# A change to a kernel

A Trainium2 kernel in raw Bass. Each change is traced through the code before it is run; then its result is given, and at the end why.

## The inputs

The reference program's inputs, by name, type and shape:

~~~text
L0_attn_x: float32 [4, 512, 1024]
L0_attn_w_qkv: float32 [1536, 1024]
L0_attn_b_qkv: float32 [1536]
L0_attn_w_o: float32 [1024, 1024]
L0_attn_b_o: float32 [1024]
L0_ffn_gate_w: float32 [8, 1024]
L0_ffn_base_w: float32 [1024, 1024]
L0_ffn_base_b: float32 [1024]
L0_ffn_lora_A: float32 [8, 16, 1024]
L0_ffn_lora_B: float32 [8, 1024, 16]
~~~

## The kernel

This version passes the check below. Parts that the changes do not touch are left out, as marked.

~~~python
from contextlib import ExitStack
import concourse.bass as bass
from concourse import mybir
F32 = mybir.dt.float32
F32R = mybir.dt.float32r
ALU = mybir.AluOpType
ACT = mybir.ActivationFunctionType
AX_X = mybir.AxisListType.X
P = 128
D = 1024
KC = D // P
BATCH, SEQ = 4, 512
NT = BATCH * SEQ // P
TT = SEQ // P
HEADS, KV, HD = 32, 8, 32
REP = HEADS // KV
NG = BATCH * KV
EXP, RANK = 8, 16
ER = EXP * RANK
AGW = EXP + ER
FW = AGW + D
EPS = 1e-5
SCALING = 2.0
INV_SQRT_HD = float(HD) ** -0.5
HALF = 512
MASKED = -1.0e30
# ... lines 27 to 32 stand in the diff
QCOLS = 2 * PAIRS * P
VD = KV * HD
QKV = QCOLS + VD
USES = PAIRS + 2
EVACS = 4 * PAIRS + TT
KROWS = 3 * HD
XRING = 3
SLOTS = 4
PIECE = 384
NPIECE = OUT_SPLIT // PIECE
WO_LOADS = 8
WO_LOAD = OUT_SPLIT // WO_LOADS
ROWS = [(0, (0, 1, 2, 3)), (1, (0, 1)), (1, (2, 3))] + [(qb, (h,)) for qb in (2, 3) for h in range(REP)]
NR = len(ROWS)
SCORES = [(kc, qb) for kc in range(TT) for qb in range(kc, TT)]
NS = len(SCORES)
SUMS = 4
FIRST = [SCORES.index((kc, kc)) for kc in range(TT)]
FFN_ORDER = (6, 0, 1, 3, 4, 2, 5, 7)
SPILL = 256
X1 = 3
# ... lines 54 to 60 stand in the diff
             "V0 V1 V2 V3 D".split()]
ROW_BANKS = (0, 1, 2, 7)
SHORT = NG - 3
PRIME_AT, PRIME_STEP = 13, 3
EARLY = (("R", 0), ("R", 1), ("T", 0), ("R", 2))
def ring_units():
    step = [(what[0], int(what[1:] or 0)) for what in ORDER if what[0] in "RT"]
    units = [("R", 0, i, i % 2) for i in range(NR)]
    for n in range(-1, NG):
        order = list(EARLY) + [unit for unit in step if unit not in EARLY] if n == 0 else step
        for at, (kind, i) in enumerate(order):
# ... lines 72 to 80 left out
    at = [u[:3] for u in RING].index(unit)
# ... lines 82 to 87 left out
    return EVACS * b + (4 * i if i <= PAIRS else 4 * PAIRS + 2 * (i - PAIRS))
def sums_by(n):
    return SUMS * n - (1 if n > SHORT else 0)
def wait(eng, sem, value):
    if value > 0:
        eng.wait_ge(sem, value)
def tile_after(b, p):
    if b == 0:
# ... lines 96 to 103 stand in the diff
    v_scratch = nc.dram_tensor("v_scratch", [NT, P, VD], F32).ap()
    att_scratch = nc.dram_tensor("att_scratch", [BATCH, KV, P, SEQ], F32).ap()
    den_scratch = nc.dram_tensor("den_scratch", [BATCH, KV, REP, SEQ], F32).ap()
    inv_scratch = nc.dram_tensor("inv_scratch", [BATCH, KV, REP, SEQ], F32).ap()
    with ExitStack() as ctx:
        arena_bytes, arena_at = 212800, 16512
        ctx.enter_context(nc.sbuf_tensor("arena", [P, arena_bytes], mybir.dt.uint8))
        start = arena_at + 128
        limit = arena_at + arena_bytes
        def sem(name):
            return ctx.enter_context(nc.semaphore(name))
        class Map:
            def __init__(self, at, size=None):
                self.at = at
                self.end = limit if size is None else at + size
            def __call__(self, name, shape, dtype=F32):
                size = mybir.dt.size(dtype)
                for n in shape[1:]:
                    size *= n
                t = nc.alloc_sbuf_tensor_at(name, shape, dtype, offset=self.at)
                self.at += -(-size // 32) * 32
                assert self.at <= self.end, (name, self.at - self.end)
                return t
        m = Map(start)
# ... lines 128 to 133 stand in the diff
        ln_ve = [m(f"ln_ve{j}", [P, 1]) for j in range(LN)]
        ln_mm = [m(f"ln_mm{j}", [P, 1]) for j in range(LN)]
        minus_half = m("minus_half", [P, 1])
        bias_qk = m("bias_qk", [P, 2 * PAIRS])
        bias_v = m("bias_v", [P, VD])
        row_top = [m(f"row_top{j}", [P, REP, TT]) for j in range(2)]
        shift_h = [m(f"shift_h{j}", [REP * TT, P], F32R) for j in range(2)]
        shift_l = [m(f"shift_l{j}", [REP * TT, P], F32R) for j in range(2)]
# ... lines 142 to 147 left out
        e_size = XRING * D * 4
# ... lines 149 to 155 left out
        for j, at in enumerate((c_at, d_at)):
# ... lines 157 to 160 left out
        x_first = [m(f"x_first{j}", [P, D]) for j in range(TT)]
        m = Map(e_at, e_size)
        x_ring = [m(f"x_ring{j}", [P, D]) for j in range(XRING)]
# ... lines 164 to 177 left out
        bo_row = m("bo_row", [P, D])
        bf_row = m("bf_row", [P, D])
# ... lines 180 to 194 left out
        y = m("y", [P, D])
        x1_at = m.at
        att = [m("att0", [P, SEQ])]
        m = Map(x1_at + D * 4, D * 4)
# ... lines 199 to 211 left out
        z = m("z", [P, D])
        x1_last = Map(m.at)("x1_2", [P, D])
        after_x1 = m.at + D * 4
# ... lines 215 to 218 left out
        m = Map(x1_at, 2 * D * 4)
        x1 = [m(f"x1_{j}", [P, D]) for j in range(2)] + [x1_last]
        m = Map(sums_at, 2 * D * 4)
        xt2_h = m("xt2_h", [P, KC, P], F32R)
        xt2_l = m("xt2_l", [P, KC, P], F32R)
        m = Map(v_at, 2 * D * 4)
# ... lines 225 to 227 left out
        before = m("before", [P, EXP, EXP])
# ... lines 229 to 240 left out
        bank = [ctx.enter_context(nc.psum_tensor(f"bank{i}", [P, HALF], F32)) for i in range(8)]
# ... lines 242 to 275 left out
        shift_sb = sem("shift_sb")
# ... lines 277 to 297 left out
        res_loaded = [sem(f"res_loaded{j}") for j in range(X1)]
# ... lines 299 to 306 left out
        xt2_ready = sem("xt2_ready")
        ffn_ps = sem("ffn_ps")
# ... lines 309 to 313 left out
        lora_ps = sem("lora_ps")
        z_step = sem("z_step")
        z_scale = sem("z_scale")
        z_norm = sem("z_norm")
        out_stored = sem("out_stored")
# ... lines 319 to 328 left out
        def pairs_stored(eng, last):
            for j in range(2):
                eng.wait_ge(qk_stored[j], 32 * ((last - j) // 2 + 1))
# ... lines 332 to 334 left out
        def xt_bank(t, h):
            return bank[6 * (t % 2) + h] if t < TT else bank[h]
        def row_bank(n, i):
            return bank[RING_BANK["R", n, i]]
        def inverses(t):
            return (den_first, den_second, den_i)[min(t, 2)]
        def score_bank(n, i):
            return bank[3 + (NS * n + i + 1) % 3]
        def den_bank(n):
            return bank[7] if n >= NG - 2 else bank[6]
        def shift_bank(n):
            return bank[RING_BANK["T", n, 0]]
        @block.sync
        def _(sp):
            def load_first(t):
                sp.dma_start(x_first[t][:], x[t]).then_inc(first_loaded[t], 16)
            def load_wq(c, j):
                cols = slice(WQ_FIRST * j, WQ_FIRST if j == 0 else QKV)
                sp.dma_start(wq_raw[:, c, cols], w_qkv[:, c, cols]).then_inc(wq_loaded[j][c], 16)
            def load_x(t):
                r = (t - TT) % XRING
                wait(sp, xt_ps, t - XRING + 1 if t >= TT + XRING else 0)
# ... lines 357 to 382 left out
            def load_group(n):
# ... lines 384 to 387 left out
                elif n == SLOTS - 1:
# ... lines 389 to 392 left out
                cols = slice(REP * SEQ * (g % 2), REP * SEQ * (g % 2) + REP * SEQ)
# ... lines 394 to 397 left out
                sp.dma_start(q_dst[0:2 * HD, :], q[:, cols]).then_inc(qk_loaded[s], 16)
                sp.dma_start(q_dst[2 * HD:KROWS, :], q[0:HD, cols]).then_inc(qk_loaded[s], 16)
# ... lines 400 to 410 left out
            def load_shift(n):
                s = n % SLOTS
                sp.wait_ge(shift_sb, n + 1)
                for i, part in enumerate((shift_h, shift_l)):
                    dst = q_t[s][KROWS + i:KROWS + i + 1, :, :].bitcast(F32)
                    sp.dma_start(dst, part[n % 2][:].bitcast(F32)).then_inc(shift_loaded[s], 16)
            def load_out(i):
                cols = slice(WO_LOAD * i, WO_LOAD * (i + 1))
                sp.wait_ge(proj_ps, PROJECTED)
                sp.dma_start(wo_raw[:, cols], w_out[:, cols]).then_inc(wo_loaded[i], 16)
# ... lines 421 to 426 left out
            def load_sums(b):
                sp.wait_ge(den_stored, 16 * KV * (b + 1))
                wait(sp, inv_stored, 16 * b)
# ... lines 430 to 433 left out
            for b in range(BATCH):
                for p in range(PAIRS):
                    if b == BATCH - 1 and p == 0:
                        sp.wait_ge(proj_ps, 2 * USES * (BATCH - 1))
                        sp.dma_start(row_mask[:], row_mask_h).then_inc(mask_loaded, 16)
                        for n in range(SLOTS):
                            load_group(n)
                    store_pair(b, p)
                    t = tile_after(b, p)
                    if t is not None and t + XRING < NT:
                        load_x(t + XRING)
# ... lines 445 to 450 stand in the diff
            def load_ffn(c):
                sp.dma_start(wf_raw[c][:], w_ffn[:, c, :]).then_inc(wf_loaded[c], 16)
            def load_att(t):
                b = t // TT
                if t == 0:
                    sp.wait_ge(pv_ps, KV * (BATCH - 1))
                else:
                    sp.wait_ge(at_ready, t)
# ... lines 459 to 462 left out
            def load_inverses(t):
# ... lines 464 to 466 left out
                elif t == 1:
                    sp.wait_ge(row_max, NR * NG)
                    sp.wait_ge(score_ps, NS * (NG - 1))
                elif t == 2:
# ... lines 471 to 477 left out
                    sp.dma_start(dst[HD * h:HD * h + HD, :, :], src.partition_broadcast(HD)).then_inc(inv_loaded, 16)
            def load_res(t):
                if t == 0:
                    sp.wait_ge(att_stored[0], 16 * (NG // 2))
                elif t == 1:
                    sp.wait_ge(den_stored, 16 * NG)
                    sp.wait_ge(att_stored[1], 16 * (NG // 2))
                elif t >= X1:
# ... lines 486 to 492 stand in the diff
                if n >= KV and n % KV == 1:
                    load_sums(n // KV - 1)
                if n >= KV and n % KV == 5:
                    store_inverses(n // KV - 1)
                if n > 0:
                    store_att(n - 1)
                    if n < NG - 1:
# ... lines 500 to 504 left out
                if n == WO_LOADS + 3:
                    sp.dma_start(bf_row[:], b_ffn[0].partition_broadcast(P)).then_inc(late_loaded, 16)
# ... lines 507 to 534 left out
            sp.wait_ge(den_ps, NG)
            load_ffn(5)
            load_ffn(7)
            load_att(2)
            load_inverses(2)
            store_att(NG - 1)
            store_den(NG - 1)
            load_res(1)
# ... lines 543 to 551 stand in the diff
                    load_inverses(t + 2)
# ... lines 553 to 559 stand in the diff
        @block.gpsimd
        def _(pool):
            def scale_and_shift(j, count, before_it):
                nc.gpsimd.tensor_tensor(ln_rs[j][:], ln_ve[j][:], minus_half[:], ALU.pow).then_inc(count, 1)
                pool.wait_ge(count, before_it + 1)
                nc.gpsimd.tensor_tensor(ln_nm[j][:], ln_mm[j][:], ln_rs[j][:], ALU.mult).then_inc(count, 1)
            def scale1(t):
                pool.wait_ge(ln1_step, 5 * t + 5)
                scale_and_shift(t % LN, ln1_norm, 2 * t)
            def rope_pair(b, p):
# ... lines 570 to 576 left out
                nc.gpsimd.tensor_tensor(r[:, 1, 0, :], r[:, 1, 0, :], r[:, 1, 1, :], ALU.add).then_inc(rope_sum, 1)
# ... lines 578 to 585 left out
            for b in range(BATCH):
                for p in range(PAIRS):
                    rope_pair(b, p)
                    t = tile_after(b, p)
                    if t is not None and t + 2 < NT:
                        scale1(t + 2)
            def scale_y(t):
                pool.wait_ge(y_step, 13 * t + 7)
                wait(pool, y_norm, 2 * t)
# ... lines 595 to 601 left out
            def add_keys(n, i, total, a, b):
                pool.wait_ge(prob_ready, NS * n + b + 1)
                if i == 0:
                    wait(pool, den_ps, n - 1)
                elif i == 1:
# ... lines 607 to 610 left out
                first = total if a is None else prob[n % 2][:, a, :, :]
                nc.gpsimd.tensor_tensor(total, first, prob[n % 2][:, b, :, :], ALU.add).then_inc(prob_summed, 1)
            def piece_lo(i):
                cols = slice(PIECE * i, PIECE * (i + 1))
                pool.wait_ge(wo_hi, i + 1)
                nc.gpsimd.tensor_tensor(wo_l[:, cols], wo_raw[:, cols], wo_h[:, cols].bitcast(F32), ALU.subtract
# ... lines 617 to 626 left out
                if n < NG - 1:
                    add_keys(n, 1, total[:, 1, :, :], None, SCORES.index((2, 3)))
                    add_keys(n, 2, total[:, 0, :, :], None, FIRST[2])
                    if n != SHORT:
                        add_keys(n, 3, total[:, 1, :, :], None, FIRST[3])
                if 1 <= n <= NPIECE:
                    piece_lo(n - 1)
            def scale_x1(t):
# ... lines 635 to 641 stand in the diff
                if t > 0:
                    scale_z(t - 1)
                if t + 1 < NT:
                    scale_y(t + 1)
                    scale_x1(t + 1)
        @block.scalar
        def _(act):
            def normalise1(t):
                j = t % LN
                act.wait_ge(ln1_norm, 2 * t + 2)
                nc.scalar.activation(x_in(t)[:], x_in(t)[:], ACT.Identity, bias=ln_nm[j][:], scale=ln_rs[j][:]
                                     ).then_inc(xn_ready, 1)
            def transposed1(t):
                b, tt = t // TT, t % TT
                wait(act, proj_ps, 2 * USES * (b - 1))
                act.wait_ge(xt_ps, t + 1)
                for h in range(2):
                    last = nc.scalar.copy(xt_h[b % 2][:, 4 * h:4 * h + 4, P * tt:P * tt + P],
                                          xt_bank(t, h)[:].rearrange("p (c t) -> p c t", t=P))
                last.then_inc(xt_hi, 1)
            def wq_to_hi(c, j):
                cols = slice(WQ_FIRST * j, WQ_FIRST if j == 0 else QKV)
                act.wait_ge(wq_loaded[j][c], 16)
                nc.scalar.copy(wq_h[:, c, cols], wq_raw[:, c, cols]).then_inc(wq_hi, 1)
# ... lines 666 to 694 left out
            def shift_to_hi(n):
                act.wait_ge(shift_ps, n + 1)
                if n >= 2:
                    act.wait_ge(shift_loaded[(n - 2) % SLOTS], 32 * ((n - 2) // SLOTS + 1))
                nc.scalar.activation(shift_h[n % 2][:], shift_bank(n)[0:REP * TT, 0:P], ACT.Copy, scale=-1.0
                                     ).then_inc(shift_hi, 1)
            for b in range(BATCH):
                for p in range(PAIRS):
                    rope_to_hi(b, p)
                    t = tile_after(b, p)
                    if t is not None:
                        ready_for(t)
                    if b == BATCH - 1 and p == 2:
                        shift_to_hi(0)
            shift_to_hi(1)
            def piece_hi(i):
                cols = slice(PIECE * i, PIECE * (i + 1))
                act.wait_ge(wo_loaded[(PIECE * (i + 1) - 1) // WO_LOAD], 16)
                nc.scalar.copy(wo_h[:, cols], wo_raw[:, cols]).then_inc(wo_hi, 1)
            def exps(n, i):
                if i == 0:
                    if n == 0:
                        act.wait_ge(proj_ps, PROJECTED)
                    wait(act, pv_ps, n - 1)
                    wait(act, den_ps, n - 1)
# ... lines 720 to 724 left out
                nc.scalar.activation(prob[n % 2][:, i, :, :].rearrange("p h q -> p (h q)"),
                                     score_bank(n, i)[:], ACT.Exp, scale=INV_SQRT_HD
                                     ).then_inc(prob_ready, 1)
            def split_att(t):
                act.wait_ge(att_scaled, t + 1)
                wait(act, o_ps, 2 * t)
                nc.scalar.copy(at_h[:], at_raw[:]).then_inc(at_hi, 1)
            def split_ffn(i):
                c = FFN_ORDER[i]
                act.wait_ge(wf_loaded[c], 16)
                nc.scalar.copy(wf_h[c][:], wf_raw[c][:]).then_inc(wf_hi, 1)
            def copy_values(n):
                act.wait_ge(pv_ps, n + 1)
                wait(act, att_stored[n % 2], 16 * (n // 2))
                nc.scalar.copy(att[n % 2][:], bank[6][:]).then_inc(att_ready, 1)
            def copy_sums(n):
                act.wait_ge(den_ps, n + 1)
                wait(act, den_stored, 16 * n)
                nc.scalar.copy(den_sb[:], den_bank(n)[:]).then_inc(den_ready, 1)
            for n in range(NG):
# ... lines 745 to 749 left out
                if n == NG - 2:
                    split_att(0)
                if 0 < n < NG - 1:
                    copy_values(n - 1)
                if 0 < n < NG - 2:
                    shift_to_hi(n + 1)
                exps(n, 3)
                exps(n, 4)
# ... lines 758 to 767 stand in the diff
                    exps(n, i)
                if n == NG - 5:
                    split_ffn(0)
            def normalise_y(t):
                act.wait_ge(y_scale, 4 * t + 2)
                nc.scalar.activation(y[:], y[:], ACT.Identity, bias=ln_nm[0][:], scale=ln_rs[0][:]
                                     ).then_inc(y_norm, 1)
            def normalise_x1(t):
                act.wait_ge(y_scale, 4 * t + 4)
                nc.scalar.activation(y[:], x1[t % X1][:], ACT.Identity, bias=ln_nm[0][:], scale=ln_rs[0][:]
                                     ).then_inc(y_norm, 1)
            def transposed2(t):
                act.wait_ge(xt2_ps, t + 1)
                for h in range(2):
                    nc.scalar.copy(xt2_h[:, 4 * h:4 * h + 4, :].rearrange("p c t -> p (c t)"), bank[2 + h][:]
                                   ).then_inc(xt2_hi, 1)
            def gate(t):
                act.wait_ge(gate_step, 12 * t + 2)
                nc.scalar.activation(gate_e[:], logit[:], ACT.Exp, bias=neg_top[:]).then_inc(gate_exp, 1)
            def low_to_sbuf(t):
                act.wait_ge(low_ps, t + 1)
# ... lines 789 to 807 stand in the diff
            for t in range(NT + 1):
                if t == NT - 1:
                    low_to_sbuf(t - 1)
                if 1 <= t < NT:
                    transposed2(t)
# ... lines 813 to 819 stand in the diff
                    split_att(t + 2)
                if t + 1 < NT:
                    normalise_x1(t + 1)
                if t < NT:
                    gate(t)
        @block.vector
        def _(dve):
            def statistics(src, j, count, before_it):
# ... lines 828 to 836 stand in the diff
            def stats1(t):
                x_wait(dve, t)
                wait(dve, xn_ready, t - LN + 1)
                statistics(x_in(t), t % LN, ln1_step, 5 * t)
            def lo1(t):
                b, tt = t // TT, t % TT
                dve.wait_ge(xt_hi, t + 1)
                for h in range(2):
                    part = (slice(None), slice(4 * h, 4 * h + 4), slice(P * tt, P * tt + P))
                    last = nc.vector.tensor_tensor(
                        xt_l[b % 2][part], xt_bank(t, h)[:].rearrange("p (c t) -> p c t", t=P),
                        xt_h[b % 2][part].bitcast(F32), ALU.subtract)
                last.then_inc(xt_ready, 1)
            def wq_to_lo(c, j):
                cols = slice(WQ_FIRST * j, WQ_FIRST if j == 0 else QKV)
                dve.wait_ge(wq_hi, KC * j + c + 1)
                nc.vector.tensor_tensor(wq_l[:, c, cols], wq_raw[:, c, cols], wq_h[:, c, cols].bitcast(F32),
                                        ALU.subtract).then_inc(wq_ready, 1)
            def rope_half(b, p, i):
# ... lines 856 to 859 left out
                half = bank[2 + 2 * (u % 3) + i]
                bias = bias_qk[:, 2 * p + i:2 * p + i + 1]
                dve.wait_ge(proj_ps, 2 * u + i + 1)
                for j, factor in enumerate((cos_sb, sin_sb) if i == 0 else (sin_sb, cos_sb)):
                    nc.vector.scalar_tensor_tensor(out=r[:, j, i, :], in0=half[:], scalar=bias, in1=factor[:],
                                                   op0=ALU.add, op1=ALU.mult).then_inc(evac, 1)
            def v_bias(t):
# ... lines 867 to 869 left out
                wait(dve, v_stored[t % 2], 16 * (t // 2))
                nc.vector.tensor_tensor(v_out[t % 2][:], bank[2 + 2 * (u % 3) + tt % 2][:, 0:VD], bias_v[:], ALU.add
                                        ).then_inc(evac, 1)
            def maxima(n, i):
# ... lines 874 to 878 left out
                if i == 0:
                    wait(dve, shift_ps, n - 1)
                for at, h in enumerate(heads):
                    row = row_bank(n, i)[:, w * at:w * at + w]
                    last = nc.vector.tensor_tensor_reduce(
                        out=row, in0=row, in1=row_mask[:, SEQ - w:SEQ], scale=1.0, scalar=LOWEST,
                        op0=ALU.add, op1=ALU.max, accum_out=row_top[n % 2][:, h, qb:qb + 1])
                last.then_inc(row_max, 1)
            def shift_lo(n):
                dve.wait_ge(shift_hi, n + 1)
                nc.vector.scalar_tensor_tensor(out=shift_l[n % 2][:], in0=shift_bank(n)[0:REP * TT, 0:P], scalar=-1.0,
                                               in1=shift_h[n % 2][:].bitcast(F32), op0=ALU.mult, op1=ALU.subtract
                                               ).then_inc(shift_sb, 1)
# ... lines 892 to 913 left out
            for b in range(BATCH - 1):
                for p in range(PAIRS):
# ... lines 916 to 918 left out
                    if t is not None:
# ... lines 920 to 947 left out
            def scale_att(t):
                dve.wait_ge(att_loaded, 16 * (t + 1))
                dve.wait_ge(inv_loaded, 16 * REP * (t + 1))
                nc.vector.tensor_tensor(at_raw[:], at_raw[:], inverses(t)[:], ALU.mult
# ... lines 952 to 955 left out
            def project_bias(t, n):
                if n == 0:
                    wait(dve, xt2_ps, t)
                dve.wait_ge(o_ps, 2 * t + n + 1)
                cols = slice(HALF * n, HALF * n + HALF)
                nc.vector.tensor_tensor(y[:, cols], bank[n][:], bo_row[:, cols], ALU.add).then_inc(y_step, 1)
            def y_statistics(t):
                dve.wait_ge(y_step, 13 * t + 2)
                statistics(y, 0, y_step, 13 * t + 2)
            def residual1(t):
                s, r = 13 * t, t % X1
                dve.wait_ge(res_loaded[r], 16 * (t // X1) + 16)
                dve.wait_ge(y_norm, 2 * t + 1)
# ... lines 969 to 976 stand in the diff
                        xt2_l[:, part, :].rearrange("p c t -> p (c t)"), bank[2 + h][:],
                        xt2_h[:, part, :].rearrange("p c t -> p (c t)").bitcast(F32), ALU.subtract
                        ).then_inc(xt2_ready, 1)
            def gate(t):
                s = 12 * t
                def step(ins):
                    ins.then_inc(gate_step, 1)
                dve.wait_ge(ffn_ps, 3 * t + 1)
                step(nc.vector.tensor_copy(logit[:], bank[4][:, 0:EXP]))
# ... lines 986 to 992 left out
                step(nc.vector.tensor_tensor(equal[:], equal[:], before[:], ALU.mult))
                dve.wait_ge(gate_step, s + 5)
                step(nc.vector.tensor_tensor(later[:], later[:], equal[:], ALU.add))
                dve.wait_ge(gate_step, s + 6)
                step(nc.vector.tensor_reduce(rank[:], later[:], AX_X, ALU.add))
                dve.wait_ge(gate_step, s + 7)
                dve.wait_ge(gate_exp, t + 1)
                step(nc.vector.scalar_tensor_tensor(out=gate_w[:], in0=rank[:], scalar=1.5, in1=gate_e[:],
                                                    op0=ALU.is_lt, op1=ALU.mult))
                dve.wait_ge(gate_step, s + 8)
                step(nc.vector.tensor_reduce(gate_s[:], gate_w[:], AX_X, ALU.add))
                dve.wait_ge(gate_step, s + 9)
                step(nc.vector.reciprocal(gate_r[:], gate_s[:]))
                dve.wait_ge(gate_step, s + 10)
                step(nc.vector.tensor_scalar(gate_w[:], gate_w[:], gate_r[:], SCALING, ALU.mult, ALU.mult))
                dve.wait_ge(gate_step, s + 11)
                wait(dve, low_ps, t)
                step(nc.vector.tensor_tensor(low[:], bank[4][:, EXP:AGW].rearrange("p (e r) -> p e r", r=RANK),
                                             gate_w[:].unsqueeze(2).broadcast_to([P, EXP, RANK]), ALU.mult))
            def low_lo(t):
# ... lines 1013 to 1041 stand in the diff
                nc.vector.tensor_tensor(wf_l[c][:], wf_raw[c][:], wf_h[c][:].bitcast(F32), ALU.subtract
                                        ).then_inc(wf_ready, 1)
            def sum_last(n):
                wait(dve, den_ps, n - 1)
                dve.wait_ge(prob_ready, NS * n + SCORES.index((1, 3)) + 1)
                p = prob[n % 2]
                nc.vector.tensor_tensor(key_sum[n % 2][:, 1, :, :], p[:, SCORES.index((0, 3)), :, :],
                                        p[:, SCORES.index((1, 3)), :, :], ALU.add).then_inc(last_summed, 1)
# ... lines 1050 to 1084 left out
            dve.wait_ge(y_scale, 4)
            split_ffn(3)
            split_ffn(4)
            project_bias(1, 0)
            lo2(0)
            split_ffn(5)
            split_ffn(6)
            split_ffn(7)
# ... lines 1093 to 1103 stand in the diff
                if 0 < t < NT - 2:
                    scale_att(t + 2)
                if t + 1 < NT:
                    project_bias(t + 1, 1)
                    y_statistics(t + 1)
# ... lines 1109 to 1115 stand in the diff
                if t == 0:
                    dve.wait_ge(y_scale, 4 * (t + 1) + 4)
                if t + 2 < NT:
                    split_att(t + 2)
                if t == 1:
                    invert_sums(BATCH - 1)
                if t == 0:
                    dve.wait_ge(late_loaded, 16 * (N_LATE + 1))
# ... lines 1124 to 1126 left out
        def _(pe):
# ... lines 1128 to 1132 left out
            def transpose1(t):
# ... lines 1134 to 1136 left out
                for c in range(KC):
                    last = nc.tensor.transpose(xt_bank(t, c // 4)[:, P * (c % 4):P * (c % 4) + P],
                                               x_in(t)[:, P * c:P * c + P], ident[:])
                last.then_inc(xt_ps, 1)
            def project_chunk(b, p, i, c):
                cols = slice(P * (2 * p + i), P * (2 * p + i) + P)
                dst = bank[2 + 2 * ((USES * b + p) % 3) + i]
                return product(dst[:], wq_h[:, c, cols], wq_l[:, c, cols], xt_h[b % 2][:, c, :], xt_l[b % 2][:, c, :],
                               c == 0, c == KC - 1)
            def project_pair(b, p):
# ... lines 1147 to 1149 left out
                wait(pe, evac, evacs(u - 2) if u >= 3 else 0)
                for i in range(2):
                    for c in range(KC):
                        last = project_chunk(b, p, i, c)
                        if c == KC - 1:
                            last.then_inc(proj_ps, 1)
# ... lines 1156 to 1161 left out
            def project_v(b, tt):
# ... lines 1163 to 1165 left out
                rows = slice(P * tt, P * tt + P)
                for c in range(KC):
                    last = product(bank[2 + 2 * (u % 3) + tt % 2][:, 0:VD], xt_h[b % 2][:, c, rows],
                                   xt_l[b % 2][:, c, rows], wq_h[:, c, QCOLS:QKV], wq_l[:, c, QCOLS:QKV],
                                   c == 0, c == KC - 1)
                last.then_inc(proj_ps, 1)
            def ring_free(kind, n, i):
                before_it = ring_before((kind, n, i))
                if before_it is None:
                    wait(pe, evac, EVACS * BATCH if n >= 2 else 0)
                elif before_it[0] == "R":
                    pe.wait_ge(row_max, NR * before_it[1] + before_it[2] + 1)
                else:
                    pe.wait_ge(shift_sb, before_it[1] + 1)
            def row_scores(n, i):
# ... lines 1181 to 1189 left out
                for at, h in enumerate(heads):
                    last = mm(dst[:, w * at:w * at + w], q_t[s][0:KROWS, h, P * qb:P * qb + P], k_t[s][0:KROWS, 0:w],
                              start=(at == 0), stop=True, skip_group_check=True)
                last.then_inc(row_ps, 1)
            def shift_transpose(n):
                pe.wait_ge(row_max, NR * (n + 1))
                ring_free("T", n, 0)
                nc.tensor.transpose(shift_bank(n)[0:REP * TT, 0:P], row_top[n % 2][:].rearrange("p h b -> p (h b)"),
                                    ident[:]).then_inc(shift_ps, 1)
            def scores(n, i):
# ... lines 1200 to 1206 left out
                wait(pe, prob_ready, NS * n + i - 2)
# ... lines 1208 to 1211 left out
            def weigh(n, kc):
                b, g = n // KV, n % KV
                if kc == 0:
                    wait(pe, den_ready, min(n, NG - 2))
# ... lines 1216 to 1218 left out
                first, last_of = FIRST[kc], FIRST[kc] + TT - kc
                pe.wait_ge(prob_ready, NS * n + last_of)
                pe.wait_ge(prob_masked, TT * n + kc + 1)
                for h in range(REP):
                    last = mm(bank[6][HD * h:HD * h + HD, P * kc:SEQ].rearrange("p (b q) -> p b q", q=P),
                              v_sb[b % 2][:, kc, HD * g:HD * g + HD], prob[n % 2][:, first:last_of, h, :],
                              start=(kc == 0), stop=(kc == TT - 1), skip_group_check=True)
                if kc == TT - 1:
                    last.then_inc(pv_ps, 1)
            def denominators(n):
# ... lines 1229 to 1231 left out
                elif n == NG - 2:
                    pe.wait_ge(row_max, NR * NG)
                    pe.wait_ge(shift_sb, NG)
# ... lines 1235 to 1248 left out
                for h in range(REP):
                    dst = den_bank(n)[HD * h:HD * h + HD, :].rearrange("p (b q) -> p b q", q=P)
                    last = mm(dst[:, 1:2, :], ones[:], p[:, FIRST[1]:FIRST[1] + 1, h, :], start=False, stop=True,
# ... lines 1252 to 1257 left out
                if n in (SHORT, NG - 1):
                    for h in range(REP):
                        dst = den_bank(n)[HD * h:HD * h + HD, :].rearrange("p (b q) -> p b q", q=P)
                        last = mm(dst[:, 3:4, :], ones[:], p[:, FIRST[3]:FIRST[3] + 1, h, :], start=False, stop=True,
                                  skip_group_check=True)
                last.then_inc(den_ps, 1)
# ... lines 1264 to 1266 left out
            def half_chunk(c, half):
                cols = slice(SEQ // 2 * half, SEQ // 2 * half + SEQ // 2)
                banks = [bank[2 + j] for j in range(4)]
                weights = [slice(P * j, P * j + P) for j in range(4)]
                pe.wait_ge(wq_hi, c + 1)
                pe.wait_ge(xt_hi, 2 * half + 2)
                for j in range(4):
                    mm(banks[j][:, cols], wq_h[:, c, weights[j]], xt_h[0][:, c, cols], start=(c == 0 and half == 0),
                       stop=False, skip_group_check=True)
                pe.wait_ge(wq_ready, c + 1)
                for j in range(4):
                    mm(banks[j][:, cols], wq_l[:, c, weights[j]], xt_h[0][:, c, cols], start=False, stop=False,
                       skip_group_check=True)
                pe.wait_ge(xt_ready, 2 * half + 2)
                for j in range(4):
                    mm(banks[j][:, cols], wq_h[:, c, weights[j]], xt_l[0][:, c, cols], start=False, stop=False,
# ... lines 1283 to 1291 left out
            for c in range(HALVES, KC):
                pe.wait_ge(wq_ready, c + 1)
                for p in range(2):
                    for i in range(2):
                        last = project_chunk(0, p, i, c)
                        if c == KC - 1:
                            last.then_inc(proj_ps, 1)
# ... lines 1299 to 1325 left out
            def project_out_chunk(t, n, c):
                cols = slice(D * c + HALF * n, D * c + HALF * n + HALF)
                last = product(bank[n][:], at_h[:, c, :], at_l[:, c, :], wo_h[:, cols], wo_l[:, cols], c == 0,
                               c == KC - 1)
                if c == KC - 1:
                    last.then_inc(o_ps, 1)
            def project_out(t, n):
                if n == 0:
                    pe.wait_ge(at_ready, t + 1)
                wait(pe, y_step, 13 * (t - 1) + n + 1)
                for c in range(KC):
                    project_out_chunk(t, n, c)
            def project_first(n, c):
# ... lines 1339 to 1345 stand in the diff
                kind, i = what[0], int(what[1:] or 0)
                if n == 0 and (what in ("S0", "S1") or (kind, i) in EARLY):
                    return
                if kind == "S" and n < NG:
                    scores(n, i)
                if kind == "R" and n + 2 < NG:
                    row_scores(n + 2, i)
                if kind == "T" and n + 1 < NG:
# ... lines 1354 to 1356 left out
                if kind == "D" and n > 0:
                    denominators(n - 1)
                if kind == "O":
                    project_first(n - (NG - 2), i)
            for n in range(NG + 1):
                for what in (ORDER if n < NG - 2 else ORDER_OUT[n - NG + 2]):
                    step2(n, what)
            def transpose2(t):
                pe.wait_ge(y_norm, 2 * t + 2)
                wait(pe, xt2_ready, 2 * t)
                for c in range(KC):
# ... lines 1368 to 1385 stand in the diff
                nc.tensor.transpose(bank[7][:, 0:P], low[:].rearrange("p e r -> p (e r)"), ident[:]).then_inc(low_ps, 1)
# ... lines 1387 to 1393 stand in the diff
                                   False, True)
                    last.then_inc(lora_ps, 1)
            project_out(1, 0)
            transpose2(0)
            project_out(1, 1)
            for t in range(NT):
                if t == NT - 1:
                    transpose_low(t - 1)
# ... lines 1402 to 1404 left out
                    transpose_low(t - 1)
                if 2 <= t + 1 < NT:
                    project_out(t + 1, 0)
                if t > 0:
                    lora(t - 1)
                if 2 <= t + 1 < NT:
                    project_out(t + 1, 1)
                if t < NT - 1:
# ... lines 1413 to 1420 stand in the diff
    import numpy as np
    import concourse.bacc as bacc
    from concourse import mybir as mb
    from concourse.bass_utils import run_bass_kernel_spmd
    order = []
    for p in range(PAIRS):
        for i in range(2):
            heads = [8 * p + h for h in range(8)]
            order.append(np.array([h * HD + 2 * d + i for d in range(HD // 2) for h in heads]))
    order = np.concatenate(order)
# ... lines 1431 to 1434 left out
    w_qkv = by_partition(arr["L0_attn_w_qkv"][np.concatenate([order, v_order])].T)
    w_o = by_partition(arr["L0_attn_w_o"].T).reshape(P, KC * D)
    lora_b = arr["L0_ffn_lora_B"].transpose(0, 2, 1).reshape(ER, D)
    w_ffn = np.concatenate([arr["L0_ffn_gate_w"].T, arr["L0_ffn_lora_A"].reshape(ER, D).T, arr["L0_ffn_base_w"].T], 1)
# ... lines 1439 to 1441 left out
    def table(t):
        return np.ascontiguousarray(np.repeat(t.T, P // (HD // 2), axis=0))
    causal = np.where(np.tril(np.ones((P, P), bool)), 0.0, MASKED).astype(np.float32)
    inputs = {
        "x": np.ascontiguousarray(arr["L0_attn_x"].reshape(NT, P, D)),
        "w_qkv": w_qkv,
        "b_qk": np.ascontiguousarray(arr["L0_attn_b_qkv"][order].reshape(2 * PAIRS, P).T),
# ... lines 1449 to 1461 left out
    out = nc.dram_tensor("out", (NT, P, D), mb.dt.float32, kind="ExternalOutput").ap()
    build(nc, *aps, out)
    result = run_bass_kernel_spmd(nc, [inputs], core_ids=[0])
    return result.results[0]["out"].reshape(BATCH, SEQ, D)
~~~

## The check

Each version is built for the chip and then run in the instruction-level simulator with its race detector on. The run must end, and the outputs must be finite and agree with the reference within bounds. A version can fail by a data race, a semaphore race, a deadlock, NaN or inf, wrong values, a read of memory that it has not written, or a refusal by the build. The simulator fills memory that was never written with NaN and refuses most reads of bytes that still belong to an earlier tile.

## Change 1, to the kernel above

~~~diff
--- before.py
+++ after.py
@@ -27,6 +27,8 @@
 LOWEST = -3.0e38
 OUT_SPLIT = (KC + 1) * D
 FFN_COLS = [(0, AGW + 256), (AGW + 256, 384), (AGW + 640, 384)]
+LAST_COLS = [(0, AGW + 256), (AGW + 256, 512), (AGW + 768, 256)]
+LAST_STATS = [(0, 512), (512, 256), (768, 256)]
 PAIRS = 5
 WQ_FIRST = 4 * P
 HALVES = 4
@@ -54,7 +56,7 @@
 LN = 3
 ORDER = ("S0 R0 R1 S1 S2 V0 V1 V2 V3 R2 T R3 R4 "
          "S3 S4 S5 R5 D S6 R6 R7 S7 R8 S8 S9 R9 R10").split()
-ORDER_OUT = [("S0 S1 S2 V0 V1 V2 V3 S3 S4 S5 D T S6 S7 O0 S8 O1 S9 O2 "
+ORDER_OUT = [("S0 S1 S2 V0 V1 V2 V3 S3 S4 S5 T D S6 S7 O0 S8 O1 S9 O2 "
               "O3 O4 O5 O6 O7").split(),
              ("S0 O0 S1 O1 S2 O2 S3 O3 V0 V1 V2 V3 S4 O4 S5 O5 S6 O6 S7 O7 "
               "S8 S9 D").split(),
@@ -96,8 +98,8 @@
         return TT + p - 1 if p > 0 else None
     t = TT * (b + 1) + p
     return t if p < TT and t < NT else None
-def final_cols(t):
-    return [slice(0, HALF), slice(HALF, D)] if t == NT - 1 else [slice(0, D)]
+def ffn_cols(t):
+    return LAST_COLS if t == NT - 1 else FFN_COLS
 def build(nc, x, w_qkv, b_qk, b_v, w_out, b_o, w_ffn, b_ffn, cos_t, sin_t, ident_h, row_mask_h, before_h, out):
     q_scratch = nc.dram_tensor("q_scratch", [BATCH, PAIRS - 1, 2, 2, P, SEQ], F32).ap()
     k_scratch = nc.dram_tensor("k_scratch", [BATCH, 2, 2, P, SEQ], F32).ap()
@@ -128,6 +130,7 @@
         ident = m("ident", [P, P])
         ones = m("ones", [P, HD])
         ln_st = [m(f"ln_st{j}", [P, 2, 6]) for j in range(LN)]
+        ln_last = m("ln_last", [P, len(LAST_STATS), 6])
         ln_mv = [m(f"ln_mv{j}", [P, 2]) for j in range(LN)]
         ln_rs = [m(f"ln_rs{j}", [P, 1]) for j in range(LN)]
         ln_nm = [m(f"ln_nm{j}", [P, 1]) for j in range(LN)]
@@ -445,6 +448,8 @@
                     if b == BATCH - 1 and p == 3:
                         load_shift(0)
                 for t in range(TT * b, TT * b + TT):
+                    if t == NT - 2:
+                        load_shift(1)
                     store_v(t)
             load_v(0)
             load_out(0)
@@ -486,7 +491,7 @@
                     sp.wait_ge(z_step, 9 * (t - X1) + 9)
                 sp.dma_start(x1[t % X1][:], x[t]).then_inc(res_loaded[t % X1], 16)
             for n in range(NG):
-                if n + 1 < NG:
+                if 0 < n < NG - 1:
                     load_shift(n + 1)
                 if 1 <= n < WO_LOADS:
                     load_out(n)
@@ -543,9 +548,13 @@
             load_res(2)
             load_sums(BATCH - 1)
             def store_out(t):
-                for i, cols in enumerate(final_cols(t)):
-                    sp.wait_ge(z_step, 9 * t + 9 + i)
-                    sp.dma_start(out[t][:, cols], z[:, cols]).then_inc(out_stored, 16)
+                sp.wait_ge(z_step, 9 * t + 9)
+                sp.dma_start(out[t], z[:]).then_inc(out_stored, 16)
+            def store_last(t):
+                sp.wait_ge(z_step, 9 * t + 11)
+                sp.dma_start(out[t][:, HALF:D], z[:, HALF:D]).then_inc(out_stored, 16)
+                sp.wait_ge(z_norm, t + 2)
+                sp.dma_start(out[t][:, 0:HALF], z[:, 0:HALF]).then_inc(out_stored, 16)
             for t in range(NT + 1):
                 if 0 < t < NT - 2:
                     load_att(t + 2)
@@ -553,7 +562,10 @@
                 if t == 2:
                     store_inverses(BATCH - 1)
                 if t > 0:
-                    store_out(t - 1)
+                    if t < NT:
+                        store_out(t - 1)
+                    else:
+                        store_last(t - 1)
                     if t + 2 < NT:
                         load_res(t + 2)
             sp.wait_ge(out_stored, 16 * (NT + 1))
@@ -635,7 +647,7 @@
                 pool.wait_ge(y_step, 13 * t + 13)
                 scale_and_shift(0, y_scale, 4 * t + 2)
             def scale_z(t):
-                pool.wait_ge(z_step, 9 * t + 8)
+                pool.wait_ge(z_step, 9 * t + (9 if t == NT - 1 else 8))
                 scale_and_shift(1, z_scale, 2 * t)
             scale_x1(0)
             for t in range(NT + 1):
@@ -758,10 +770,10 @@
                 if 1 <= n <= NPIECE:
                     piece_hi(n - 1)
                 exps(n, 5)
+                if n == NG - 2:
+                    shift_to_hi(n + 1)
                 if 0 < n < NG - 1:
                     copy_sums(n - 1)
-                    if n == NG - 2:
-                        shift_to_hi(n + 1)
                 elif n > 0:
                     copy_values(n - 1)
                 for i in range(6, NS):
@@ -789,19 +801,23 @@
                 nc.scalar.copy(low_h[:], bank[7][:, 0:P]).then_inc(low_hi, 1)
             def normalise_z(t):
                 act.wait_ge(z_scale, 2 * t + 2)
-                for cols in final_cols(t):
-                    nc.scalar.activation(z[:, cols], z[:, cols], ACT.Identity, bias=ln_nm[1][:],
-                                         scale=ln_rs[1][:]).then_inc(z_norm, 1)
+                nc.scalar.activation(z[:], z[:], ACT.Identity, bias=ln_nm[1][:], scale=ln_rs[1][:]).then_inc(z_norm, 1)
+            def normalise_last(t):
+                act.wait_ge(z_scale, 2 * t + 2)
+                nc.scalar.activation(z[:, HALF:D], z[:, HALF:D], ACT.Identity, bias=ln_nm[1][:], scale=ln_rs[1][:]
+                                     ).then_inc(z_norm, 1)
+                act.wait_ge(z_step, 9 * t + 10)
+                nc.scalar.activation(z[:, 0:HALF], z[:, 0:HALF], ACT.Identity, bias=ln_nm[1][:]).then_inc(z_norm, 1)
             split_att(1)
             split_ffn(2)
             copy_sums(NG - 2)
             normalise_y(0)
             copy_values(NG - 1)
             split_ffn(3)
+            normalise_x1(0)
             split_ffn(4)
-            normalise_x1(0)
+            transposed2(0)
             copy_sums(NG - 1)
-            transposed2(0)
             split_ffn(5)
             split_ffn(6)
             split_ffn(7)
@@ -813,7 +829,10 @@
                 if t > 0:
                     if t != NT - 1:
                         low_to_sbuf(t - 1)
-                    normalise_z(t - 1)
+                    if t < NT:
+                        normalise_z(t - 1)
+                    else:
+                        normalise_last(t - 1)
                 if t + 1 < NT:
                     normalise_y(t + 1)
                 if t + 2 < NT:
@@ -828,9 +847,9 @@
                 for h in range(2):
                     nc.vector.bn_stats(ln_st[j][:, h, :], src[:, HALF * h:HALF * h + HALF]).then_inc(count, 1)
                 moments(j, count, before_it)
-            def moments(j, count, before_it):
+            def moments(j, count, before_it, parts=None):
                 dve.wait_ge(count, before_it + 2)
-                nc.vector.bn_aggr(ln_mv[j][:], ln_st[j][:]).then_inc(count, 1)
+                nc.vector.bn_aggr(ln_mv[j][:], ln_st[j][:] if parts is None else parts).then_inc(count, 1)
                 dve.wait_ge(count, before_it + 3)
                 nc.vector.tensor_scalar(ln_ve[j][:], ln_mv[j][:, 1:2], EPS, None, ALU.add).then_inc(count, 1)
                 nc.vector.tensor_scalar(ln_mm[j][:], ln_mv[j][:, 0:1], -1.0, None, ALU.mult).then_inc(count, 1)
@@ -969,8 +988,8 @@
                 nc.vector.tensor_tensor(x1[r][:], y[:], x1[r][:], ALU.add).then_inc(y_step, 1)
                 dve.wait_ge(y_step, s + 8)
                 statistics(x1[r], 0, y_step, s + 8)
-            def lo2(t):
-                for h in range(2):
+            def lo2(t, halves=(0, 1)):
+                for h in halves:
                     dve.wait_ge(xt2_hi, 2 * t + h + 1)
                     part = slice(4 * h, 4 * h + 4)
                     nc.vector.tensor_tensor(
@@ -1013,29 +1032,46 @@
                 dve.wait_ge(low_hi, t + 1)
                 nc.vector.tensor_tensor(low_l[:], bank[7][:, 0:P], low_h[:].bitcast(F32), ALU.subtract
                                         ).then_inc(low_ready, 1)
-            def ffn_sum(t):
+            def ffn_add(t, b):
+                if b == 0:
+                    wait(dve, out_stored, 16 * t)
+                at, w = ffn_cols(t)[b]
+                lo = max(at, AGW)
+                dve.wait_ge(lora_ps, 3 * t + b + 1)
+                cols = slice(lo - AGW, at + w - AGW)
+                nc.vector.tensor_tensor(z[:, cols], bank[4 + b][:, lo - at:w], bf_row[:, cols], ALU.add
+                                        ).then_inc(z_step, 1)
+            def ffn_sum(t, first=0):
+                for b in range(first, 3):
+                    ffn_add(t, b)
+                dve.wait_ge(z_step, 9 * t + 3)
+                statistics(z, 1, z_step, 9 * t + 3)
+            def last_part(i):
+                at, w = LAST_STATS[i]
+                nc.vector.bn_stats(ln_last[:, i, :], z[:, at:at + w]).then_inc(z_step, 1)
+            def last_sum(t):
                 s = 9 * t
-                wait(dve, out_stored, 16 * t)
-                for b, (at, w) in enumerate(FFN_COLS):
-                    lo = max(at, AGW)
-                    if t == NT - 1 and b == 2:
-                        dve.wait_ge(z_step, s + 2)
-                        nc.vector.bn_stats(ln_st[1][:, 0, :], z[:, 0:HALF]).then_inc(z_step, 1)
-                    dve.wait_ge(lora_ps, 3 * t + b + 1)
-                    cols = slice(lo - AGW, at + w - AGW)
-                    nc.vector.tensor_tensor(z[:, cols], bank[4 + b][:, lo - at:w], bf_row[:, cols], ALU.add
-                                            ).then_inc(z_step, 1)
-                if t == NT - 1:
-                    dve.wait_ge(z_step, s + 4)
-                    nc.vector.bn_stats(ln_st[1][:, 1, :], z[:, HALF:D]).then_inc(z_step, 1)
-                    moments(1, z_step, s + 3)
-                else:
-                    dve.wait_ge(z_step, s + 3)
-                    statistics(z, 1, z_step, s + 3)
+                ffn_add(t, 0)
+                ffn_add(t, 1)
+                dve.wait_ge(z_step, s + 2)
+                last_part(0)
+                last_part(1)
+                ffn_add(t, 2)
+                dve.wait_ge(z_step, s + 5)
+                last_part(2)
+                moments(1, z_step, s + 4, ln_last[:])
             def residual2(t):
-                for i, cols in enumerate(final_cols(t)):
-                    dve.wait_ge(z_norm, t + 1 + i)
-                    nc.vector.tensor_tensor(z[:, cols], z[:, cols], x1[t % X1][:, cols], ALU.add).then_inc(z_step, 1)
+                dve.wait_ge(z_norm, t + 1)
+                nc.vector.tensor_tensor(z[:], z[:], x1[t % X1][:], ALU.add).then_inc(z_step, 1)
+            def last_residual(t):
+                dve.wait_ge(z_scale, 2 * t + 1)
+                low_half, high_half = slice(0, HALF), slice(HALF, D)
+                nc.vector.scalar_tensor_tensor(out=z[:, low_half], in0=z[:, low_half], scalar=ln_rs[1][:],
+                                               in1=x1[t % X1][:, low_half], op0=ALU.mult, op1=ALU.add
+                                               ).then_inc(z_step, 1)
+                dve.wait_ge(z_norm, t + 1)
+                nc.vector.tensor_tensor(z[:, high_half], z[:, high_half], x1[t % X1][:, high_half], ALU.add
+                                        ).then_inc(z_step, 1)
             def split_ffn(i):
                 c = FFN_ORDER[i]
                 dve.wait_ge(wf_hi, i + 1)
@@ -1093,11 +1129,17 @@
             for t in range(NT + 1):
                 if t == NT - 1:
                     low_lo(t - 1)
-                if 1 <= t < NT:
+                    lo2(t, (0,))
+                    ffn_add(t - 1, 0)
+                    lo2(t, (1,))
+                    ffn_sum(t - 1, 1)
+                elif t == NT:
+                    low_lo(t - 1)
+                    last_sum(t - 1)
+                    last_residual(t - 1)
+                elif t > 0:
                     lo2(t)
-                if t > 0:
-                    if t != NT - 1:
-                        low_lo(t - 1)
+                    low_lo(t - 1)
                     ffn_sum(t - 1)
                 if t > 0 and t + 1 < NT:
                     project_bias(t + 1, 0)
@@ -1109,7 +1151,7 @@
                 if t == 0:
                     dve.wait_ge(y_scale, 4 * (t + 1) + 2)
                     scale_att(2)
-                if t > 0:
+                if 0 < t < NT:
                     residual2(t - 1)
                 if t + 1 < NT:
                     residual1(t + 1)
@@ -1339,7 +1381,6 @@
                 if n == 0 and c == 0:
                     pe.wait_ge(at_ready, 1)
                     pe.wait_ge(row_max, NR * NG)
-                    pe.wait_ge(shift_sb, NG)
                     pe.wait_ge(wo_ready, NPIECE)
                 project_out_chunk(0, n, c)
             def step2(n, what):
@@ -1368,18 +1409,24 @@
                     last = nc.tensor.transpose(bank[2 + c // 4][:, P * (c % 4):P * (c % 4) + P],
                                                y[:, P * c:P * c + P], ident[:])
                 last.then_inc(xt2_ps, 1)
-            def ffn(t, blocks=range(3)):
+            def ffn(t, blocks=range(3), chunks=range(KC)):
+                order = range(KC) if t == NT - 1 else FFN_ORDER
                 for b in blocks:
-                    at, w = FFN_COLS[b]
-                    wait(pe, z_step, 9 * (t - 1) + b + 1)
-                    for i, c in enumerate(FFN_ORDER):
-                        if b == 0 and i == 0:
+                    at, w = ffn_cols(t)[b]
+                    if 0 in chunks:
+                        wait(pe, z_step, 9 * (t - 1) + b + 1)
+                    for i in chunks:
+                        c = order[i]
+                        if b == 0 and t == NT - 1 and i % (KC // 2) == 0:
+                            pe.wait_ge(xt2_ready, 2 * t + 1 + i // (KC // 2))
+                        elif b == 0 and i == 0:
                             pe.wait_ge(xt2_ready, 2 * t + 2)
                         if t == 0 and b == 0:
                             pe.wait_ge(wf_ready, i + 1)
                         last = product(bank[4 + b][:, 0:w], xt2_h[:, c, :], xt2_l[:, c, :], wf_h[c][:, at:at + w],
                                        wf_l[c][:, at:at + w], i == 0, False)
-                    last.then_inc(ffn_ps, 1)
+                    if KC - 1 in chunks:
+                        last.then_inc(ffn_ps, 1)
             def transpose_low(t):
                 pe.wait_ge(gate_step, 12 * t + 12)
                 wait(pe, low_ready, t)
@@ -1387,7 +1434,7 @@
             def lora(t, blocks=range(3)):
                 pe.wait_ge(low_ready, t + 1)
                 for b in blocks:
-                    at, w = FFN_COLS[b]
+                    at, w = ffn_cols(t)[b]
                     lo = max(at, AGW)
                     cols = slice(KC * D + lo - AGW, KC * D + at + w - AGW)
                     last = product(bank[4 + b][:, lo - at:w], low_h[:], low_l[:], wo_h[:, cols], wo_l[:, cols],
@@ -1413,8 +1460,9 @@
                     ffn(t)
             ffn(NT - 1, (0, 1))
             transpose_low(NT - 1)
+            ffn(NT - 1, (2,), range(0, 3))
             lora(NT - 1, (0, 1))
-            ffn(NT - 1, (2,))
+            ffn(NT - 1, (2,), range(3, KC))
             lora(NT - 1, (2,))
 def kernel(L0_attn_x, L0_attn_w_qkv, L0_attn_b_qkv, L0_attn_w_o, L0_attn_b_o, L0_ffn_gate_w, L0_ffn_base_w,
            L0_ffn_base_b, L0_ffn_lora_A, L0_ffn_lora_B):
~~~

### Trace

1. Inventory, in diff order.
 - `LAST_COLS`, `LAST_STATS`: new widths for tile 15.
 - `ORDER_OUT[0]`: `T` moves before `D` on PE.
 - `ffn_cols(t)` replaces `final_cols`.
 - `ln_last`: new SBUF [P,3,6].
 - SP: `load_shift(1)` moves before `store_v(14)`; the later loop covers n=1..30.
 - `store_out` becomes whole-tile; `store_last` is new.
 - Pool: `scale_z(15)` waits one more.
 - ACT: `shift_to_hi(31)` precedes `copy_sums(29)`; `normalise_last`; reordered prologue.
 - DVE: `moments` gets `parts`; `lo2` by halves; `ffn_add`, `last_sum`, `last_residual`.
 - DVE loop: new order at t=15 and 16.
 - PE: `pe.wait_ge(shift_sb, NG)` removed; `ffn` takes chunks; `lora` uses the new columns; tail interleaved.

2. Widths. AGW = 8+128 = 136. `LAST_COLS` gives (0,392), (392,512), (904,256), ending at 1160 = FW. Bank 5 takes 512 fp32, exactly 2 KiB; the Trainium skill's PSUM page allows one matmul output of that size. z columns become 0:256, 256:768, 768:1024. `lora` columns run from KC*D to KC*D+1024, inside `OUT_SPLIT`.

3. `z_step` for t=15, s=135. Two adds make s+2; `last_part(0)` reads z[0:512] and `last_part(1)` z[512:768], both covered by `dve.wait_ge(z_step, s + 2)`. They make s+4 and the third add s+5. `last_part(2)` waits for s+5 and makes s+6. `moments(1, z_step, s + 4, ...)` waits for s+6, makes s+7, waits for s+7, then makes s+9. `scale_z(15)` waits for 9*15+9 = s+9. The ordinary tile still has 3+2+1+2+1 = 9, and its pool wait of 8 stands.

4. Is `ln_last` sound? All 18 columns are written by three `bn_stats` before `bn_aggr`. Parts hold 512, 256 and 256 elements, so the merge must weight by count. The Trainium skill does not say how it merges; each record has six words, the same record type as `ln_st`, and nothing printed suggests equal weighting. This leaves a little doubt. It costs 72 bytes, padded to 96; the arena total cannot be formed from printed lines.

5. Tail algebra and order. Pool raises `z_scale` to 31 after `ln_rs[1]` and 32 after `ln_nm[1]`. DVE waits for 2*15+1 = 31 and forms z_low*rs + x1_low, making s+10. ACT waits for 32, normalises the high half (`z_norm` 16), waits for s+10, then adds the bias nm to the low half (`z_norm` 17). Low result: z*rs + x1 + nm, the intended value. DVE waits for `z_norm` 16 before the high add, s+11. Halves are disjoint while both engines run. No cycle arises: ACT's second wait needs only DVE's first instruction, which needs only pool.

6. Stores. `store_last` waits for s+11 for the high half and `z_norm` 17 for the low half. `z_norm` counts 15 whole-tile increments plus 2 = 17. `out_stored`: 15 whole stores plus 2 = 17*16, equal to `16 * (NT + 1)`. `ffn_add(15,0)` waits for 240, which needs all fifteen earlier stores complete, since no sixteenth has been issued. Overwriting z is therefore ordered.

7. DVE at t=15. `low_lo(14)` needs `low_hi` 15; ACT's `low_to_sbuf(14)` is first in its t=15 trip and PE's `transpose_low(14)` first in its own. `lo2(15,(0,))` makes `xt2_ready` 31; `ffn_add(14,0)` waits for `lora_ps` 43, whose PE `lora(14)` needs `low_ready` 15, already posted. Then half 1 makes 32, and `ffn_sum(14,1)` does adds 1 and 2. `residual2(14)` runs for `0 < t < NT`; `last_residual(15)` takes t=16. No wait points forward.

8. PE `ffn(15)`. Block 0 waits for `z_step` 127 (bank 4 evacuated), then `xt2_ready` 31 at i=0 and 32 at i=4. Order is `range(KC)`, so i=0..3 use c=0..3, which half 0 wrote. Block 1 waits for 128, block 2 for 129 at chunk 0. The split `range(0,3)` then `range(3,KC)` has one start at i=0 and one `ffn_ps` increment at the end. Between them `lora` writes banks 4 and 5, so bank 6's open group keeps its bits. `lora(15,(0,1))` needs `low_ready` 16 from `low_lo(15)`, which DVE issues first at t=16; ACT's `low_to_sbuf(15)` is likewise at t=16 because 16 != 15. DVE reads of banks 4 and 5 follow `lora_ps` 46 and 47 while PE is on bank 6. No bank is shared.

9. `load_shift(1)` earlier. SP now waits for `shift_sb` 2 before `store_v(14)`. Question: does `shift_lo(1)` depend on that store? `v_bias(14)` needs `v_stored[0]` 112, stores 0..12; `v_bias(15)` needs `v_stored[1]` 112, stores 1..13. All are issued before. `shift_to_hi(1)` needs `shift_ps` 2; `EARLY` puts that transpose ahead of step 0, and groups 0 to 3 are already loaded at p=0. DVE and PE lines around it are left out, but no printed wait there reaches `v_stored` of 14 or 15, `load_v(0)` or `load_out(0)`. Loads 2..31 follow from n=1..30, so none is lost. Rows 96 and 97 of `q_t[1]` are disjoint from the group load.

10. `T` before `D` at n=30. `shift_transpose(31)` needs `row_max` NR*32; its row scores were issued at step 29. `sum_last(30)` waits for `den_ps` 29, which is denominators 0..28, so holding `denominators(29)` behind T closes no printed cycle. ACT moves the same way, `shift_to_hi(31)` before `copy_sums(29)`, both still before `exps(30, 6)`.

11. Removed `shift_sb` wait. `project_first` at n=30 writes `bank[0]`, at n=31 `bank[1]`. Would shift 31 still be read there? The assignment lines 72 to 80 are left out. The printed order has T fourth in a step (R0 R1 R2 T) over `ROW_BANKS = (0, 1, 2, 7)`, with `enumerate(order)` and twelve units a step: that points to bank 7. `denominators(30)`, the first writer of bank 7 for denominators, keeps `pe.wait_ge(shift_sb, NG)`, as that bank needs. Row maxima in banks 0 and 1 remain covered by `row_max, NR * NG`. Probable, though not proven, that nothing else needed the wait.

12. ACT prologue. `normalise_x1(0)` needs `y_scale` 4; DVE waits for the same before its `split_ffn(3)`, so ACT's later `split_ffn(4)` is not in that chain. `transposed2(0)` now precedes `copy_sums(31)`. It needs PE to pass `denominators(31)`, which needs bank 7 read by `copy_sums(30)`, issued earlier. `project_out(1,0)` needs `at_ready` 2, from `split_att(1)` first. SP's `store_den(31)` waits for `den_ready` 32, but only `load_res(1)` and later work follow it. `xt2_h` lies at `sums_at`, the key sums; PE's in-order completion puts `denominators(31)` before `xt2_ps`. Bank 7 is next written by `transpose_low(0)`, after `gate(0)` on ACT, which follows `copy_sums(31)`.

13. Weighing. Every printed count and order closes. The riskiest access is PE's write of bank 0 without the `shift_sb` wait, closed by T's place over `ROW_BANKS` and the wait kept in `denominators`; a wrong bank there would be a race. Smaller doubts are the unequal `bn_aggr` parts and SP's earlier wait. The forecast is that the version passes.

Verdict before the run: it passes the check (chance of passing: 84 in 100).

### Result

The version passed the check. It also gave the right result on a Trainium2 chip.

## Why change 1 passed

A near version failed with a data race:

~~~text
RaceCondition: Single-core race (core 0)
READ(ln_mm1_68) without proper synchronization with prior op WRITE(ln_mm1_68) which is DVE instruction #1953, but this READ is only synchronized with DVE instructions through #1952.
Prior Instruction I-6496 : DVE TensorScalarPtr out=[dt.float32@ln_mm1_68_set:[[1, 128], [1, 1]]] in=[dt.float32@ln_mv1_56_set:[[2, 128], [1, 1]], -1] op0=AluOpType.mult reverse0=False op1=AluOpType.bypass reverse1=False apply_transpose=False is_tensor_scalar_addr=False is_scalar_tensor_tensor=False is_tensor_tensor_scan=False negate_second_output=False  update:S[z_step]++1
[cut]
~~~

From that version to this one:

~~~diff
--- before.py
+++ after.py
@@ -648,5 +648,5 @@
                 scale_and_shift(0, y_scale, 4 * t + 2)
             def scale_z(t):
-                pool.wait_ge(z_step, 9 * t + 8)
+                pool.wait_ge(z_step, 9 * t + (9 if t == NT - 1 else 8))
                 scale_and_shift(1, z_scale, 2 * t)
             scale_x1(0)
~~~

The likeliest place to break is the count on `z_step` for the last tile. An ordinary tile reaches the end of `moments` after 3 adds, 2 `bn_stats`, 1 `bn_aggr` and 2 `tensor_scalar`, which is 8. Tile 15 uses three `bn_stats` through `last_part`, so the same point is 9. The last increment belongs to `ln_mm[j]`, which Pool's `ln_nm` multiply reads. `pool.wait_ge(z_step, 9 * t + (9 if t == NT - 1 else 8))` waits for 144 there, so both `ln_ve[1]` and `ln_mm[1]` are written.

The near version waited for 9*15+8 = 143. That covers the `ln_ve` write but not the `ln_mm` write after it. The message agrees: the read of `ln_mm1_68` is synchronized through DVE instruction #1952, while the writer is #1953, I-6496, a multiply from `ln_mv1_56` that increments `z_step`. The reader's own line is cut; it is likely the Pool `ALU.mult` in `scale_and_shift`. Its inner wait on `z_scale` orders only Pool's own power step.

The rule comes from the code and the message: a semaphore wait does not cover a write issued after the last increment it counts. In ordinary tiles 8 is enough, because only two `bn_stats` precede `bn_aggr`. How often a chip would read the stale value is not run.

The trace in hindsight. The forecast was right. Step 3 decided it: s+6, s+7, s+9 recount correctly, and `scale_z(15)` waits for s+9, exactly what the near version lacked.

Step 8 is false in "while PE is on bank 6": `lora_ps` 46 frees bank 4 while PE goes on to `lora` block 1 in bank 5; only after 47 does it return to bank 6. The banks still differ.

Step 11 guessed T's bank from left-out lines. Step 12's key-sum placement and step 9's DVE and PE surroundings rested on left-out lines too. The pass settles, for the check, the unequal `bn_aggr` parts of step 4, the earlier `load_shift(1)` and the dropped `shift_sb` wait; the chip run gave right values.

To carry over. When a change adds an increment to a counted semaphore on one trip only, recount every wait on that semaphore for that trip, and check that the waiting engine's last-read operand is covered by the last counted write.
